# A change to a kernel

A Trainium2 kernel in Tile for eight cores. Each change is traced through the code before it is run; then its result is given, and at the end why.

## The inputs

From the reference program:

~~~python
kernel_name = 'mk_prb_d2_jaxref_r8_de883c'
~~~

The reference program's inputs, by name, type and shape, before any split over the cores:

~~~text
L0_attn_x: bfloat16 [32, 256, 128]
L0_attn_Wq: bfloat16 [128, 128]
L0_attn_bq: bfloat16 [128]
L0_attn_Wk: bfloat16 [128, 128]
L0_attn_bk: bfloat16 [128]
L0_attn_Wv: bfloat16 [128, 128]
L0_attn_bv: bfloat16 [128]
L0_attn_Wo: bfloat16 [128, 128]
L0_attn_bo: bfloat16 [128]
L0_ffn_gate_w: bfloat16 [8, 128]
L0_ffn_gate_b: bfloat16 [8]
L0_ffn_w1: bfloat16 [8, 512, 128]
L0_ffn_b1: bfloat16 [8, 512]
L0_ffn_w2: bfloat16 [8, 128, 512]
L0_ffn_b2: bfloat16 [8, 128]
L1_attn_W_qkv: bfloat16 [128, 384]
L1_attn_b_qkv: bfloat16 [384]
L1_attn_ln_w: bfloat16 [128]
L1_attn_ln_b: bfloat16 [128]
L1_ffn_shared_w1: bfloat16 [512, 128]
L1_ffn_shared_w2: bfloat16 [128, 512]
L1_ffn_experts_w1: bfloat16 [8, 512, 128]
L1_ffn_experts_w2: bfloat16 [8, 128, 512]
L1_ffn_gate_w: bfloat16 [8, 128]
~~~

## The kernel

This version passes the check below. Lines that stand in the diff are not repeated here, as marked.

~~~python
# ... lines 1 to 3 stand in the diff
from concourse.kernels.custom_comms.mesh import tile_mesh_allgather_device
BF = mybir.dt.bfloat16
HF = mybir.dt.float16
F32 = mybir.dt.float32
ALU = mybir.AluOpType
ACT = mybir.ActivationFunctionType
# ... lines 10 to 15 stand in the diff
        "L0_ffn_w1": (ALL, None, None),
# ... lines 17 to 108 stand in the diff
                V.bn_stats(out=stt[:, i, :], in_=src[:, i, :])
                V.bn_aggr(out=mv[:, i, :], in_=stt[:, i, :])
            rs = wk.tile([128, 8], F32, name="rs", tag="rs")
            S.activation(out=rs[:], in_=mv[:, :, 1], func=ACT.Sqrt, bias=epst[:])
# ... lines 113 to 138 stand in the diff
        b1T = sb.tile([128, 32], F32, name="b1T")
# ... lines 140 to 218 stand in the diff
                    b = 2 * bp + b2
                    for g in range(2):
                        T.matmul(out=sp[:, g, b2, :], lhsT=kre[64 * g:64 * g + 64, b, 128 * kh:128 * kh + 128],
                                 rhs=qbd[64 * g:64 * g + 64, b, :, :], start=True, stop=True)
                S.activation(out=E[kh][:, 2 * bp:2 * bp + 2, :].rearrange("p b (g c) -> p g b c", g=2), in_=sp[:], func=ACT.Exp)
# ... lines 224 to 342 stand in the diff
~~~

## The check

Each version is built for the chip and then run in the instruction-level simulator with its race detector on. The run must end, and the outputs must be finite and agree with the reference within bounds. A version can fail by a data race, a semaphore race, a deadlock, NaN or inf, wrong values, a read of memory that it has not written, or a refusal by the build. The simulator fills memory that was never written with NaN and refuses most reads of bytes that still belong to an earlier tile. Tile gives a tile its slot at its first write; tiles of one tag take their slots in the order in which the code first writes them, while other ready work may be reordered; a deadlock over slots is found when the kernel is built.

## Change 1, to the kernel above

~~~diff
--- before.py
+++ after.py
@@ -1,3 +1,4 @@
+import contextlib
 import numpy as np
 import concourse.bass as bass
 from concourse import mybir
@@ -10,6 +11,7 @@
 AX = mybir.AxisListType
 RG = [list(range(8))]
 ALL = ("core_a", "core_b", "hbm")
+CAP = 64
 def input_shard_spec():
     return {
         "L0_attn_x": (None, ALL, None),
@@ -17,92 +19,104 @@
         "L0_ffn_w2": (ALL, None, None),
         "L1_ffn_experts_w1": (ALL, None, None),
         "L1_ffn_experts_w2": (ALL, None, None),
-        "L1_ffn_shared_w1": (ALL, None),
-        "L1_ffn_shared_w2": (None, ALL),
     }
 def _consts():
     p = np.arange(128)
-    ident = np.eye(128, dtype=np.float32)
-    m8 = ((p[:, None] % 64) // 8 == np.arange(8)[None]).astype(np.float32)
-    m4 = ((p[:, None] % 32) // 8 == np.arange(4)[None]).astype(np.float32)
+    m8 = ((p[:, None] % 64) // 8 == np.arange(8)[None])
+    m4 = ((p[:, None] % 32) // 8 == np.arange(4)[None])
+    cf = np.concatenate([m8, m4, (p[:, None] % 64) + 1], axis=1).astype(np.float32)
+    ident = np.eye(128)
+    upper = p[:, None] < p[None]
+    iota = np.broadcast_to(np.arange(1, CAP + 1)[None], (128, CAP))
+    ch = np.concatenate([ident, upper, iota], axis=1).astype(np.float16)
     k, q = p[:, None], p[None]
     same = (k // 32 == q // 32)
-    own = (same & (k % 32 <= q % 32)).astype(np.float32) / 64.0
-    halo = (same & (k % 32 > q % 32)).astype(np.float32) / 64.0
-    cf = np.concatenate([ident, m8, m4], axis=1)
+    own = (same & (k % 32 <= q % 32)) / 64.0
+    halo = (same & (k % 32 > q % 32)) / 64.0
     hb = np.stack([halo * (c > 0) for c in range(8)])
-    return cf.astype(np.float32), own.astype(np.float32), hb.astype(np.float32)
+    return cf, ch, own.astype(np.float32), hb.astype(np.float32)
 def kernel(tc, ins, outs):
     nc = tc.nc
     V, S, G, T, D = nc.vector, nc.scalar, nc.gpsimd, nc.tensor, nc.sync
     full = lambda t: t[tuple(slice(None) for _ in t.shape)]
     ins = {k: full(v) for k, v in ins.items()}
     out = full(outs[0])
-    cf_np, own_np, halo_np = _consts()
+    cf_np, ch_np, own_np, halo_np = _consts()
     cf_d = nc.inline_tensor(cf_np, name="cf_tab")
+    ch_d = nc.inline_tensor(ch_np, name="ch_tab")
     own_d = nc.inline_tensor(own_np, name="own_tab")
     halo_d = nc.inline_tensor(halo_np, name="halo_tab")
-    pid = D.partition_id()
-    import contextlib
     st = contextlib.ExitStack()
     with st:
         sb = st.enter_context(tc.sbuf_pool(name="sb", bufs=1))
         wk = st.enter_context(tc.sbuf_pool(name="wk", bufs=2))
         ps = st.enter_context(tc.psum_pool(name="ps", bufs=2))
         dr = st.enter_context(tc.tile_pool(name="dr", bufs=1, space=bass.MemoryType.DRAM))
+        def pst(shape, dt=F32, tag="mm"):
+            return ps.tile(shape, dt, name="pt", tag=tag, bufs={"mm": 3, "sc": 2, "d": 1}[tag])
+        epst = sb.tile([128, 1], F32, name="epst")
+        V.memset(epst[:], 1e-5)
+        warm = sb.tile([128, 1], F32, name="warm")
+        S.activation(out=warm[:], in_=epst[:], func=ACT.Sqrt, bias=epst[:])
         x_sb = sb.tile([128, 8, 128], BF, name="x_sb")
-        D.dma_start(out=x_sb[:], in_=ins["L0_attn_x"].rearrange("(n b) s d -> (b s) n d", b=4) if False else ins["L0_attn_x"][:, :, :].flatten_outer_dims().rearrange("(n p) d -> p n d", p=128))
-        cf = sb.tile([128, 140], F32, name="cf")
+        xv = ins["L0_attn_x"].flatten_outer_dims().rearrange("(p j) d -> p j d", j=8)
+        D.dma_start(out=x_sb[:, 0:4, :], in_=xv[:, 0:4, :])
+        S.dma_start(out=x_sb[:, 4:8, :], in_=xv[:, 4:8, :])
+        ch = sb.tile([128, 256 + CAP], HF, name="ch")
+        D.dma_start(out=ch[:], in_=ch_d[:, :])
+        cf = sb.tile([128, 13], F32, name="cf")
         S.dma_start(out=cf[:], in_=cf_d[:, :])
         wnat = sb.tile([128, 4, 128], BF, name="wnat")
-        for i, n in enumerate(["Wq", "Wk", "Wv", "Wo"]):
-            (D if i % 2 else S).dma_start(out=wnat[:, i, :], in_=ins["L0_attn_" + n][:, :])
-        bqk = sb.tile([128, 2], BF, name="bqk")
+        for i, n in ((1, "Wk"), (2, "Wv"), (0, "Wq"), (3, "Wo")):
+            D.dma_start(out=wnat[:, i, :], in_=ins["L0_attn_" + n])
+        bqk = sb.tile([128, 4], BF, name="bqk")
+        D.dma_start(out=bqk[:, 1:2], in_=ins["L0_attn_bk"].unsqueeze(1))
         D.dma_start(out=bqk[:, 0:1], in_=ins["L0_attn_bq"].unsqueeze(1))
-        D.dma_start(out=bqk[:, 1:2], in_=ins["L0_attn_bk"].unsqueeze(1))
         rows = sb.tile([128, 5, 128], BF, name="rows")
-        def bcast(dst, src):
-            S.dma_start(out=dst, in_=src.unsqueeze(0).broadcast_to([128, src.shape[0]]))
-        bcast(rows[:, 0, :], ins["L0_attn_bv"][:])
-        bcast(rows[:, 1, :], ins["L0_attn_bo"][:])
-        bcast(rows[:, 2, :], ins["L1_attn_b_qkv"][256:384])
-        bcast(rows[:, 3, :], ins["L1_attn_ln_w"][:])
-        bcast(rows[:, 4, :], ins["L1_attn_ln_b"][:])
+        def bcast(q, dst, src):
+            q.dma_start(out=dst, in_=src.unsqueeze(0).broadcast_to([128, src.shape[0]]))
+        bcast(D, rows[:, 0, :], ins["L0_attn_bv"])
+        wl = sb.tile([128, 24, 128], BF, name="wl", tag="wl")
+        S.dma_start(out=wl[:, 0:4, :], in_=ins["L0_ffn_w1"].rearrange("e (n p) d -> p (e n) d", p=128))
+        S.dma_start(out=wl[:, 4:8, :], in_=ins["L0_ffn_w2"].rearrange("e d (n p) -> d (e n) p", p=128))
+        gnat = sb.tile([16, 128], BF, name="gnat")
+        D.dma_start(out=gnat[0:8, :], in_=ins["L0_ffn_gate_w"])
+        D.dma_start(out=gnat[8:16, :], in_=ins["L1_ffn_gate_w"])
         gb = sb.tile([128, 8], BF, name="gb")
-        bcast(gb[:], ins["L0_ffn_gate_b"][:])
-        gnat = sb.tile([16, 128], BF, name="gnat")
-        D.dma_start(out=gnat[0:8, :], in_=ins["L0_ffn_gate_w"][:, :])
-        D.dma_start(out=gnat[8:16, :], in_=ins["L1_ffn_gate_w"][:, :])
-        wqkv = sb.tile([128, 384], BF, name="wqkv")
-        D.dma_start(out=wqkv[:], in_=ins["L1_attn_W_qkv"][:, :])
-        bqkv = sb.tile([128, 2], BF, name="bqkv")
-        D.dma_start(out=bqkv[:], in_=ins["L1_attn_b_qkv"][0:256].rearrange("(n p) -> p n", p=128), allow_slow_non_contiguous=True)
+        bcast(D, gb[:], ins["L0_ffn_gate_b"])
         b1n = sb.tile([32, 128], BF, name="b1n")
         D.dma_start(out=b1n[:], in_=ins["L0_ffn_b1"].rearrange("e (n p) -> (e n) p", p=128))
-        b2n = sb.tile([8, 128], BF, name="b2n")
-        D.dma_start(out=b2n[:], in_=ins["L0_ffn_b2"][:, :])
+        b2p = sb.tile([128, 1024], BF, name="b2p")
+        G.memset(b2p[:].bitcast(F32), 0.0)
+        D.dma_start(out=b2p[0:1, :], in_=ins["L0_ffn_b2"].flatten().unsqueeze(0))
+        D.dma_start(out=wl[:, 8:12, :], in_=ins["L1_ffn_experts_w1"].rearrange("e (n p) d -> p (e n) d", p=128))
+        D.dma_start(out=wl[:, 12:16, :], in_=ins["L1_ffn_experts_w2"].rearrange("e d (n p) -> d (e n) p", p=128))
+        D.dma_start(out=wl[:, 16:20, :], in_=ins["L1_ffn_shared_w1"].rearrange("(n p) d -> p n d", p=128))
+        D.dma_start(out=wl[:, 20:24, :], in_=ins["L1_ffn_shared_w2"].rearrange("d (n p) -> d n p", p=128))
+        pid = D.partition_id()
+        wqkv = sb.tile([128, 384], BF, name="wqkv")
+        D.dma_start(out=wqkv[:], in_=ins["L1_attn_W_qkv"])
+        D.dma_start(out=bqk[:, 2:4], in_=ins["L1_attn_b_qkv"][0:256].rearrange("(n p) -> p n", p=128), allow_slow_non_contiguous=True)
         masks = sb.tile([128, 2, 128], F32, name="masks")
         D.dma_start(out=masks[:, 0, :], in_=own_d[:, :])
         D.dma_start(out=masks[:, 1, :], in_=halo_d[bass.ds(pid, 1), :, :].flatten_outer_dims())
-        wl = sb.tile([128, 17, 128], BF, name="wl", tag="wl")
-        S.dma_start(out=wl[:, 0:4, :], in_=ins["L0_ffn_w1"].rearrange("e (n p) d -> p (e n) d", p=128))
-        S.dma_start(out=wl[:, 4:8, :], in_=ins["L0_ffn_w2"].rearrange("e d (n p) -> d (e n) p", p=128))
-        S.dma_start(out=wl[:, 8:12, :], in_=ins["L1_ffn_experts_w1"].rearrange("e (n p) d -> p (e n) d", p=128))
-        S.dma_start(out=wl[:, 12:16, :], in_=ins["L1_ffn_experts_w2"].rearrange("e d (n p) -> d (e n) p", p=128))
-        shn = sb.tile([128, 2, 128], BF, name="shn")
-        S.dma_start(out=shn[0:64, 0, :], in_=ins["L1_ffn_shared_w1"][:, :])
-        S.dma_start(out=shn[:, 1, 0:64], in_=ins["L1_ffn_shared_w2"][:, :])
-        idf = cf[:, 0:128]
-        m8 = cf[:, 128:136]
-        m4 = cf[:, 136:140]
+        bcast(D, rows[:, 1, :], ins["L0_attn_bo"])
+        bcast(D, rows[:, 2, :], ins["L1_attn_b_qkv"][256:384])
+        bcast(D, rows[:, 3, :], ins["L1_attn_ln_w"])
+        bcast(D, rows[:, 4, :], ins["L1_attn_ln_b"])
+        idh = ch[:, 0:128]
+        upp = ch[:, 128:256]
+        iot = ch[:, 256:256 + CAP]
+        m8 = cf[:, 0:8]
+        m4 = cf[:, 8:12]
+        sl1 = cf[:, 12:13]
         idb = sb.tile([128, 128], BF, name="idb")
-        V.tensor_copy(out=idb[:], in_=idf)
-        def pst(shape, dt=F32, tag="mm", bufs=None):
-            kw = {} if bufs is None else {"bufs": bufs}
-            return ps.tile(shape, dt, name="pt", tag=tag, **kw)
-        epst = sb.tile([128, 1], F32, name="epst")
-        V.memset(epst[:], 1e-5)
-        def layernorm_stats(src, name):
+        V.tensor_copy(out=idb[:], in_=idh)
+        oneh = sb.tile([128, 128], HF, name="oneh")
+        G.memset(oneh[:], 1.0)
+        oneb = sb.tile([128, 128], BF, name="oneb")
+        G.memset(oneb[:], 1.0)
+        def stats(src, act_rsqrt=True):
             stt = wk.tile([128, 8, 6], F32, name="stt", tag="stt")
             mv = wk.tile([128, 8, 2], F32, name="mv", tag="mv")
             for i in range(8):
@@ -113,26 +127,66 @@
             V.reciprocal(out=rs[:], in_=rs[:])
             return mv, rs
         def norm_t(src, name):
-            mv, rs = layernorm_stats(src, name)
-            xn = sb.tile([128, 8, 128], F32, name="xn", tag="xnf")
-            for i in range(8):
-                V.tensor_scalar(out=xn[:, i, :], in0=src[:, i, :], scalar1=mv[:, i, 0:1], scalar2=rs[:, i:i + 1], op0=ALU.subtract, op1=ALU.mult)
-            xtf = sb.tile([128, 1024], F32, name="xtf", tag="xtf")
-            xtb = sb.tile([128, 1024], HF, name="xtb_" + name, tag="xtb" if name == "l0" else "wl")
+            mv, rs = stats(src)
+            xn = sb.tile([128, 8, 128], HF, name="xn", tag="xn")
+            xT = sb.tile([128, 1024], HF, name="xT", tag="xT")
+            xTv = xT[:].rearrange("d (p j) -> d p j", j=8)
             for h in range(2):
-                pt = pst([128, 512])
+                pt = pst([128, 4, 128], HF)
                 for i in range(4):
-                    T.transpose(out=pt[:, i * 128:(i + 1) * 128], in_=xn[:, h * 4 + i, :], identity=idf)
-                V.tensor_copy(out=xtf[:, h * 512:(h + 1) * 512], in_=pt[:])
-                S.copy(out=xtb[:, h * 512:(h + 1) * 512], in_=pt[:])
-            return xtf, xtb
-        xtf, xtb = norm_t(x_sb, "l0")
+                    j = 4 * h + i
+                    V.tensor_scalar(out=xn[:, j, :], in0=src[:, j, :], scalar1=mv[:, j, 0:1], scalar2=rs[:, j:j + 1], op0=ALU.subtract, op1=ALU.mult)
+                    T.transpose(out=pt[:, i, :], in_=xn[:, j, :], identity=idh)
+                if h == 0:
+                    S.copy(out=xTv[:, :, 0:4], in_=pt[:].rearrange("d j p -> d p j"))
+                else:
+                    V.tensor_copy(out=xTv[:, :, 4:8], in_=pt[:].rearrange("d j p -> d p j"))
+            return xn, xT
         wT = sb.tile([128, 4, 128], BF, name="wT")
-        pt = pst([128, 512], BF)
-        for i in range(4):
-            T.transpose(out=pt[:, i * 128:(i + 1) * 128], in_=wnat[:, i, :], identity=idb[:])
-        V.tensor_copy(out=wT[:].rearrange("p n d -> p (n d)"), in_=pt[:])
-        gT = sb.tile([128, 16], F32, name="gT")
+        for i in (1, 2, 0, 3):
+            pt = pst([128, 128], BF)
+            T.transpose(out=pt[:], in_=wnat[:, i, :], identity=idb[:])
+            S.copy(out=wT[:, i, :], in_=pt[:])
+        bf32 = sb.tile([128, 4], F32, name="bf32")
+        V.tensor_copy(out=bf32[:, 0:2], in_=bqk[:, 0:2])
+        xn0, xT0 = norm_t(x_sb, "l0")
+        kT = sb.tile([128, 1024], HF, name="kT", tag="kT")
+        for h in range(2):
+            hs = slice(h * 512, (h + 1) * 512)
+            pt = pst([128, 512])
+            T.matmul(out=pt[:], lhsT=wT[:, 1, :], rhs=xT0[:, hs], start=True, stop=True)
+            if h == 0:
+                S.activation(out=kT[:, hs], in_=pt[:], func=ACT.Identity, bias=bf32[:, 1:2])
+            else:
+                V.tensor_scalar(out=kT[:, hs], in0=pt[:], scalar1=bf32[:, 1:2], scalar2=None, op0=ALU.add)
+        kall = sb.tile([128, 8, 1024], HF, name="kall", tag="kall")
+        tile_mesh_allgather_device(tc, kall[:], kT[:], "R p f -> S p R f", replica_groups=RG)
+        vt = sb.tile([128, 8, 128], HF, name="vt", tag="vt")
+        for h in range(2):
+            pt = pst([128, 512])
+            for i in range(4):
+                T.matmul(out=pt[:, i * 128:(i + 1) * 128], lhsT=xT0[:, (4 * h + i) * 128:(4 * h + i + 1) * 128], rhs=wT[:, 2, :], start=True, stop=True)
+            V.tensor_tensor(out=vt[:, 4 * h:4 * h + 4, :], in0=pt[:].rearrange("p (i d) -> p i d", d=128), in1=rows[:, 0:1, :].broadcast_to([128, 4, 128]), op=ALU.add)
+        vall_d = dr.tile([8, 128, 1024], HF, name="vall_d")
+        tile_mesh_allgather_device(tc, vall_d[:], vt[:].rearrange("p n d -> p (n d)"), "R p f -> S R p f", replica_groups=RG)
+        qT = sb.tile([128, 1024], HF, name="qT", tag="qT")
+        for h in range(2):
+            hs = slice(h * 512, (h + 1) * 512)
+            pt = pst([128, 512])
+            T.matmul(out=pt[:], lhsT=wT[:, 0, :], rhs=xT0[:, hs], start=True, stop=True)
+            S.activation(out=qT[:, hs], in_=pt[:], func=ACT.Identity, bias=bf32[:, 0:1])
+        qbd = sb.tile([128, 32, 8, 32], HF, name="qbd", tag="qbd")
+        for j in range(8):
+            V.tensor_scalar(out=qbd[:, :, j, :], in0=qT[:].rearrange("p (b q) -> p b q", q=32), scalar1=m8[:, j:j + 1], scalar2=None, op0=ALU.mult)
+        wtl = sb.tile([128, 24, 128], BF, name="wtl")
+        for h in range(6):
+            pt = pst([128, 512], BF)
+            for i in range(4):
+                T.transpose(out=pt[:, i * 128:(i + 1) * 128], in_=wl[:, 4 * h + i, :], identity=idb[:])
+            S.copy(out=wtl[:, 4 * h:4 * h + 4, :].rearrange("p n d -> p (n d)"), in_=pt[:])
+        w0all = sb.tile([128, 8, 1024], BF, name="w0all")
+        tile_mesh_allgather_device(tc, w0all[:], wtl[:, 0:8, :].rearrange("p n d -> p (n d)"), "R p f -> S p R f", replica_groups=RG)
+        gT = sb.tile([128, 16], HF, name="gT")
         pt = pst([128, 16], BF)
         T.transpose(out=pt[:], in_=gnat[:], identity=idb[0:16, 0:16])
         V.tensor_copy(out=gT[:], in_=pt[:])
@@ -140,79 +194,68 @@
         pt = pst([128, 32], BF)
         T.transpose(out=pt[:], in_=b1n[:], identity=idb[0:32, 0:32])
         V.tensor_copy(out=b1T[:], in_=pt[:])
-        kT = sb.tile([128, 1024], HF, name="kT", tag="kT")
-        vt = sb.tile([128, 8, 128], HF, name="vt")
-        qT = sb.tile([128, 1024], HF, name="qT", tag="qT")
-        bf32 = sb.tile([128, 4], F32, name="bf32")
-        V.tensor_copy(out=bf32[:, 0:2], in_=bqk[:])
-        V.tensor_copy(out=bf32[:, 2:4], in_=bqkv[:])
-        for h in range(2):
-            pt = pst([128, 512])
-            T.matmul(out=pt[:], lhsT=wT[:, 1, :], rhs=xtb[:, h * 512:(h + 1) * 512], start=True, stop=True)
-            V.tensor_scalar(out=kT[:, h * 512:(h + 1) * 512], in0=pt[:], scalar1=bf32[:, 1:2], scalar2=None, op0=ALU.add)
-        kall = sb.tile([128, 8, 1024], HF, name="kall", tag="big0")
-        tile_mesh_allgather_device(tc, kall[:], kT[:], "R p f -> S p R f", replica_groups=RG)
-        for h in range(2):
-            pt = pst([128, 512])
-            for i in range(4):
-                T.matmul(out=pt[:, i * 128:(i + 1) * 128], lhsT=xtb[:, (4 * h + i) * 128:(4 * h + i + 1) * 128], rhs=wT[:, 2, :], start=True, stop=True)
-            V.tensor_tensor(out=vt[:, 4 * h:4 * h + 4, :], in0=pt[:].rearrange("p (i d) -> p i d", d=128), in1=rows[:, 0:1, :].broadcast_to([128, 4, 128]), op=ALU.add)
-        vall_d = dr.tile([8, 128, 1024], HF, name="vall_d")
-        tile_mesh_allgather_device(tc, vall_d[:], vt[:].rearrange("p n d -> p (n d)"), "R p f -> S R p f", replica_groups=RG)
-        vall = sb.tile([128, 2, 4, 1024], HF, name="vall", tag="vall")
-        for R in range(8):
-            for b4 in range(4):
-                (D if b4 % 2 else S).dma_start(out=vall[32 * (R % 4):32 * (R % 4) + 32, R // 4, b4, :], in_=vall_d[R, 32 * b4:32 * b4 + 32, :])
-        for h in range(2):
-            pt = pst([128, 512])
-            T.matmul(out=pt[:], lhsT=wT[:, 0, :], rhs=xtb[:, h * 512:(h + 1) * 512], start=True, stop=True)
-            S.activation(out=qT[:, h * 512:(h + 1) * 512], in_=pt[:], func=ACT.Identity, bias=bf32[:, 0:1])
-        qbd = sb.tile([128, 32, 8, 32], HF, name="qbd", tag="qbd")
-        for j in range(8):
-            V.tensor_scalar(out=qbd[:, :, j, :], in0=qT[:].rearrange("p (b q) -> p b q", q=32), scalar1=m8[:, j:j + 1], scalar2=None, op0=ALU.mult)
-        wtl = sb.tile([128, 16, 128], BF, name="wtl")
-        for h in range(4):
-            pt = pst([128, 512], BF)
-            for i in range(4):
-                T.transpose(out=pt[:, i * 128:(i + 1) * 128], in_=wl[:, 4 * h + i, :], identity=idb[:])
-            V.tensor_copy(out=wtl[:, 4 * h:4 * h + 4, :].rearrange("p n d -> p (n d)"), in_=pt[:])
-        shl = sb.tile([128, 2, 64], BF, name="shl")
-        pt = pst([128, 128], BF)
-        T.transpose(out=pt[:, 0:64], in_=shn[0:64, 0, :], identity=idb[0:64, 0:64])
-        V.tensor_copy(out=shl[:, 0, :], in_=pt[:, 0:64])
-        pt = pst([128, 128], BF)
-        T.transpose(out=pt[0:64, :], in_=shn[:, 1, 0:64], identity=idb[:])
-        sh2 = sb.tile([64, 128], BF, name="sh2")
-        V.tensor_copy(out=sh2[:], in_=pt[0:64, :])
-        w0all = sb.tile([128, 8, 1024], BF, name="w0all")
-        tile_mesh_allgather_device(tc, w0all[:], wtl[:, 0:8, :].rearrange("p n d -> p (n d)"), "R p f -> S p R f", replica_groups=RG)
-        w1all = sb.tile([128, 8, 1024], BF, name="w1all", tag="big0")
-        tile_mesh_allgather_device(tc, w1all[:], wtl[:, 8:16, :].rearrange("p n d -> p (n d)"), "R p f -> S p R f", replica_groups=RG)
-        shall = sb.tile([128, 8, 64], BF, name="shall")
-        tile_mesh_allgather_device(tc, shall[:], shl[:, 0, :], "R p f -> S p R f", replica_groups=RG)
-        sh2d = dr.tile([8, 64, 128], BF, name="sh2d")
-        tile_mesh_allgather_device(tc, sh2d[:], sh2[:], "R p f -> S R p f", replica_groups=RG)
-        sh2all = sb.tile([128, 4, 128], BF, name="sh2all")
-        D.dma_start(out=sh2all[:], in_=sh2d[:].rearrange("(n r) p d -> (r p) n d", r=2) if False else sh2d[:].flatten_outer_dims().rearrange("(n p) d -> p n d", p=128))
-        def gate_logits(xtf, col, dst):
+        V.tensor_copy(out=bf32[:, 2:4], in_=bqk[:, 2:4])
+        def gate_logits(xT, col):
             pt = pst([128, 64])
-            for i in range(8):
-                T.matmul(out=pt[:, i * 8:(i + 1) * 8], lhsT=xtf[:, i * 128:(i + 1) * 128], rhs=gT[:, col:col + 8], start=True, stop=True)
+            xTs = xT[:].rearrange("d (p j) -> d j p", j=8)
+            for j in range(8):
+                T.matmul(out=pt[:, j * 8:(j + 1) * 8], lhsT=xTs[:, j, :], rhs=gT[:, col:col + 8], start=True, stop=True)
             return pt
-        pt = gate_logits(xtf, 0, None)
+        def route(selh, gsz, name, gates=None):
+            pt = pst([128, 8, 8])
+            T.matmul(out=pt[:].rearrange("p j e -> p (j e)"), lhsT=upp, rhs=selh[:].rearrange("p j e -> p (j e)"), start=True, stop=(gsz == 1))
+            if gsz == 2:
+                sv = selh[:].rearrange("p (a t) e -> p a t e", t=2)
+                pv = pt[:].rearrange("p (a t) e -> p a t e", t=2)
+                T.matmul(out=pv[:, :, 1, :], lhsT=oneh[:], rhs=sv[:, :, 0, :], start=False, stop=True)
+            ng = 2 if gates is not None else 1
+            pe = sb.tile([128, 2, 8, 8], HF, name="pe_" + name, tag="pe")
+            V.scalar_tensor_tensor(out=pe[:, 0, :, :], in0=pt[:], scalar=1.0, in1=selh[:], op0=ALU.add, op1=ALU.mult)
+            if gates is not None:
+                V.tensor_copy(out=pe[:, 1, :, :], in_=gates[:])
+            tp = pst([64, 2, 128], HF)
+            ts = sb.tile([64, 2, 128], HF, name="ts_" + name, tag="ts")
+            for k in range(ng):
+                T.transpose(out=tp[:, k, :], in_=pe[:, k, :, :].rearrange("p j e -> p (j e)"), identity=idh)
+            V.tensor_copy(out=ts[:, 0:ng, :], in_=tp[:, 0:ng, :])
+            return pe, ts, ng
+        def rows_bcast(ts, ng, gsz, dst, name):
+            rd = dr.tile([ng, 8, 8, 128], HF, name="rd_" + name)
+            for k in range(ng):
+                D.dma_start(out=rd[k], in_=ts[:, k, :])
+                for h in range(2):
+                    src = rd[k].rearrange("(a h t) e c -> h a t e c", h=2, t=gsz)[h]
+                    D.dma_start(out=dst[k][64 * h:64 * h + 64, :], in_=src.flatten().unsqueeze(0).broadcast_to([64, 4096]) if False else
+                                src.rearrange("a t e c -> a (t e c)").unsqueeze(0).broadcast_to([64, 8 // (2 * gsz), gsz * 1024]))
+        pt = gate_logits(xT0, 0)
         lg = sb.tile([128, 8, 8], F32, name="lg")
         V.tensor_tensor(out=lg[:], in0=pt[:].rearrange("p (i e) -> p i e", e=8), in1=gb[:].unsqueeze(1).broadcast_to([128, 8, 8]), op=ALU.add)
         mx = sb.tile([128, 8], F32, name="mx")
         V.tensor_reduce(out=mx[:], in_=lg[:], axis=AX.X, op=ALU.max)
-        g0 = sb.tile([128, 8, 8], F32, name="g0")
-        V.tensor_tensor(out=g0[:], in0=lg[:], in1=mx[:].unsqueeze(2).broadcast_to([128, 8, 8]), op=ALU.is_equal)
+        sel0 = sb.tile([128, 8, 8], HF, name="sel0")
+        V.tensor_tensor(out=sel0[:], in0=lg[:], in1=mx[:].unsqueeze(2).broadcast_to([128, 8, 8]), op=ALU.is_equal)
+        pe0, ts0, _ = route(sel0, 2, "l0")
+        P0 = sb.tile([128, 8, 8, CAP], HF, name="P0", tag="P0")
+        pb0 = sb.tile([128, 4096], HF, name="pb0", tag="pb0")
+        rows_bcast(ts0, 1, 2, [pb0], "l0")
+        for j in range(8):
+            V.tensor_tensor(out=P0[:, j, :, :], in0=iot.unsqueeze(1).broadcast_to([128, 8, CAP]),
+                            in1=pe0[:, 0, j, :].unsqueeze(2).broadcast_to([128, 8, CAP]), op=ALU.is_equal)
         kre = sb.tile([128, 32, 256], HF, name="kre", tag="kre")
         for r in range(8):
             V.tensor_copy(out=kre[:, :, 32 * r:32 * r + 32], in_=kall[:, r, :].rearrange("p (b s) -> p b s", s=32))
+        vall = sb.tile([128, 2, 4, 1024], HF, name="vall", tag="vall")
+        for R in range(8):
+            D.dma_start(out=vall[32 * (R % 4):32 * (R % 4) + 32, R // 4, :, :], in_=vall_d[R].rearrange("(b4 s) f -> s b4 f", s=32))
+        w1all = sb.tile([128, 8, 1024], BF, name="w1all", tag="kall")
+        tile_mesh_allgather_device(tc, w1all[:], wtl[:, 8:16, :].rearrange("p n d -> p (n d)"), "R p f -> S p R f", replica_groups=RG)
         R_sb = sb.tile([128, 2, 512], BF, name="R_sb")
-        E = [sb.tile([128, 32, 512], BF, name=f"E{kh}") for kh in range(2)]
+        E = [sb.tile([128, 32, 512], BF, name=f"E{kh}", tag=f"E{kh}") for kh in range(2)]
+        vv = vall[:].rearrange("p k b4 (i d) -> p k b4 i d", d=128)
+        x1 = sb.tile([128, 8, 128], F32, name="x1")
+        hT = [sb.tile([128, 4, 1024], HF, name=f"hT{kh}") for kh in range(2)]
         for kh in range(2):
-            dps = pst([128, 512], tag="d", bufs=1)
+            dps = pst([128, 512], tag="d")
             for bp in range(16):
                 sp = pst([128, 2, 2, 256], tag="sc")
                 for b2 in range(2):
@@ -224,119 +267,180 @@
                 for b2 in range(2):
                     b = 2 * bp + b2
                     T.matmul(out=dps[:], lhsT=idb[:], rhs=E[kh][:, b, :], start=(b == 0), stop=(b == 31))
-            rf = wk.tile([128, 512], F32, name="rf", tag="rf")
+            rf = wk.tile([128, 512], F32, name="rf", tag="rf", bufs=1)
             V.reciprocal(out=rf[:], in_=dps[:])
             V.tensor_copy(out=R_sb[:, kh, :], in_=rf[:])
             for q in range(8):
                 V.tensor_tensor(out=E[kh][:, 4 * q:4 * q + 4, :].bitcast(HF), in0=E[kh][:, 4 * q:4 * q + 4, :],
                                 in1=R_sb[:, kh:kh + 1, :].broadcast_to([128, 4, 512]), op=ALU.mult)
-        vv = vall[:].rearrange("p k b4 (i d) -> p k b4 i d", d=128)
-        x1 = sb.tile([128, 8, 128], F32, name="x1")
-        for i in range(8):
-            hp = pst([128, 4, 128], tag="mm")
-            for b4 in range(4):
-                b = 4 * i + b4
-                for kh in range(2):
+            for i in range(8):
+                hp = pst([128, 4, 128])
+                for b4 in range(4):
+                    b = 4 * i + b4
                     for g in range(4):
                         T.matmul(out=hp[32 * g:32 * g + 32, b4, :], lhsT=vv[:, kh, b4, i, 32 * g:32 * g + 32],
-                                 rhs=E[kh][:, b, 128 * g:128 * g + 128].bitcast(HF), start=(kh == 0), stop=(kh == 1), tile_position=(0, 32 * g))
-            hT = wk.tile([128, 4, 4, 32], HF, name="hT", tag="hT")
-            for j in range(4):
-                V.tensor_scalar(out=hT[:, j, :, :], in0=hp[:].rearrange("p b (h q) -> p b h q", q=32)[:, :, j, :], scalar1=m4[:, j:j + 1], scalar2=None, op0=ALU.mult)
-            op = pst([128, 128], tag="mm")
-            for j in range(4):
-                T.matmul(out=op[:], lhsT=hT[:, j, :, :].rearrange("p b q -> p (b q)"), rhs=wT[:, 3, :], start=(j == 0), stop=(j == 3))
-            V.tensor_tensor(out=x1[:, i, :], in0=op[:], in1=rows[:, 1, :], op=ALU.add)
-            V.tensor_tensor(out=x1[:, i, :], in0=x1[:, i, :], in1=x_sb[:, i, :], op=ALU.add)
-        b2p = pst([128, 128])
-        def ffn(xt, wall, func, bias, acc, gates, w1=None, w2=None, ne=8):
-            for e in range(ne):
-                h = wk.tile([128, 4, 1024], BF, name="h", tag="h", bufs=1)
+                                 rhs=E[kh][:, b, 128 * g:128 * g + 128].bitcast(HF), start=True, stop=True, tile_position=(0, 32 * g))
+                V.tensor_tensor(out=hT[kh][:].rearrange("p h (i b q) -> p h i b q", q=32, b=4)[:, :, i, :, :],
+                                in0=hp[:].rearrange("p b (h q) -> p h b q", q=32),
+                                in1=m4.unsqueeze(2).unsqueeze(3).broadcast_to([128, 4, 4, 32]), op=ALU.mult)
+        xp0 = sb.tile([128, 8, 4, CAP], HF, name="xp0", tag="xp0")
+        for a in range(4):
+            pt = pst([128, 512])
+            for t in range(2):
+                T.matmul(out=pt[:], lhsT=xn0[:, 2 * a + t, :], rhs=P0[:, 2 * a + t, :, :].rearrange("p e s -> p (e s)"), start=(t == 0), stop=(t == 1))
+            V.tensor_copy(out=xp0[:, :, a, :], in_=pt[:].rearrange("d (e s) -> d e s", s=CAP))
+        y0 = sb.tile([128, 8, 2, 128], HF, name="y0", tag="y0")
+        for e in range(8):
+            h0 = wk.tile([128, 4, 256], BF, name="h0", tag="h0")
+            for hp_ in range(2):
+                pt = pst([128, 2, 256])
+                for k in range(2):
+                    hb = 2 * hp_ + k
+                    T.matmul(out=pt[:, k, :], lhsT=w0all[:, e, hb * 128:(hb + 1) * 128], rhs=xp0[:, e, :, :].rearrange("d a s -> d (a s)"), start=True, stop=True)
+                for k in range(2):
+                    hb = 2 * hp_ + k
+                    S.activation(out=h0[:, hb, :], in_=pt[:, k, :], func=ACT.Relu, bias=b1T[:, e * 4 + hb:e * 4 + hb + 1])
+            pt = pst([128, 2, 128])
+            for a in range(2):
+                T.matmul(out=pt[:, a, :], lhsT=oneb[:], rhs=b2p[:, e * 128:(e + 1) * 128], start=True, stop=False)
                 for hb in range(4):
-                    pp = pst([128, 1024], tag="sc")
-                    for n in range(2):
-                        lw = wall[:, e, hb * 128:(hb + 1) * 128] if w1 is None else w1(hb)
-                        T.matmul(out=pp[:, n * 512:(n + 1) * 512], lhsT=lw, rhs=xt[:, n * 512:(n + 1) * 512], start=True, stop=True)
-                    if bias is not None:
-                        S.activation(out=h[:, hb, :], in_=pp[:], func=func, bias=bias[:, e * 4 + hb:e * 4 + hb + 1])
-                    else:
-                        S.activation(out=h[:, hb, :], in_=pp[:], func=func)
-                for i in range(8):
-                    yp = pst([128, 128], tag="mm")
-                    for hb in range(4):
-                        rw = wall[:, e, 512 + hb * 128:512 + (hb + 1) * 128] if w2 is None else w2(hb)
-                        T.matmul(out=yp[:], lhsT=h[:, hb, i * 128:(i + 1) * 128], rhs=rw, start=(hb == 0), stop=(hb == 3 and bias is None))
-                    if bias is not None:
-                        T.matmul(out=yp[:], lhsT=ones[0:1, :], rhs=b2r[0:1, e * 128:(e + 1) * 128], start=False, stop=True)
-                    if gates is None:
-                        V.tensor_tensor(out=acc[:, i, :], in0=yp[:], in1=acc[:, i, :], op=ALU.add)
-                    else:
-                        V.scalar_tensor_tensor(out=acc[:, i, :], in0=yp[:], scalar=gates[:, i, e:e + 1], in1=acc[:, i, :], op0=ALU.mult, op1=ALU.add)
-        ones = sb.tile([1, 128], BF, name="ones")
-        V.memset(ones[:], 1.0)
-        b2r = sb.tile([1, 1024], BF, name="b2r")
-        D.dma_start(out=b2r[:], in_=ins["L0_ffn_b2"].flatten().unsqueeze(0))
-        ffn(xtb, w0all, ACT.Relu, b1T, x1, g0)
-        xtf2, xtb2 = norm_t(x1, "l1")
-        pt = gate_logits(xtf2, 8, None)
+                    T.matmul(out=pt[:, a, :], lhsT=h0[:, hb, a * 128:(a + 1) * 128], rhs=w0all[:, e, 512 + hb * 128:512 + (hb + 1) * 128], start=False, stop=(hb == 3))
+            V.tensor_copy(out=y0[:, e, :, :], in_=pt[:])
+        PT0 = sb.tile([128, 4096], HF, name="PT0", tag="PT0")
+        V.tensor_scalar(out=PT0[:], in0=pb0[:], scalar1=sl1, scalar2=None, op0=ALU.is_equal)
+        PTv = PT0[:].rearrange("p (a t e c) -> p a t e c", a=2, t=2, e=8)
+        bo32 = rows[:, 1:2, :].broadcast_to([128, 4, 128])
+        for a in range(2):
+            pp = [pst([128, 2, 128]) for h in range(2)]
+            for t in range(2):
+                for e in range(8):
+                    for h in range(2):
+                        T.matmul(out=pp[h][:, t, :], lhsT=PTv[64 * h:64 * h + 64, a, t, e, :], rhs=y0[64 * h:64 * h + 64, e, a, :], start=(e == 0), stop=(e == 7))
+            for h in range(2):
+                js = slice(4 * a + 2 * h, 4 * a + 2 * h + 2)
+                V.tensor_tensor(out=x1[:, js, :], in0=pp[h][:], in1=rows[:, 1:2, :].broadcast_to([128, 2, 128]), op=ALU.add)
+        V.tensor_tensor(out=x1[:], in0=x1[:], in1=x_sb[:], op=ALU.add)
+        for h in range(2):
+            pt = pst([128, 4, 128])
+            for i in range(4):
+                j = 4 * h + i
+                n = 0
+                for kh in range(2):
+                    for hh in range(4):
+                        T.matmul(out=pt[:, i, :], lhsT=hT[kh][:, hh, :].rearrange("k (p j) -> k j p", j=8)[:, j, :], rhs=wT[:, 3, :], start=(n == 0), stop=(n == 7))
+                        n += 1
+            V.tensor_tensor(out=x1[:, 4 * h:4 * h + 4, :], in0=pt[:], in1=x1[:, 4 * h:4 * h + 4, :], op=ALU.add)
+        xn1, xT1 = norm_t(x1, "l1")
+        pt = gate_logits(xT1, 8)
         lg2 = sb.tile([128, 8, 8], F32, name="lg2")
         V.tensor_copy(out=lg2[:].rearrange("p i e -> p (i e)"), in_=pt[:])
-        m8t = sb.tile([128, 8, 8], F32, name="m8t")
+        mx8 = sb.tile([128, 8, 8], F32, name="mx8")
         for i in range(8):
-            V.max(out=m8t[:, i, :], in_=lg2[:, i, :])
-        ex = sb.tile([128, 8, 8], F32, name="ex")
-        V.tensor_tensor(out=ex[:], in0=lg2[:], in1=m8t[:, :, 0:1].broadcast_to([128, 8, 8]), op=ALU.subtract)
-        S.activation(out=ex[:], in_=ex[:], func=ACT.Exp)
-        sel = sb.tile([128, 8, 8], F32, name="sel")
-        V.tensor_tensor(out=sel[:], in0=lg2[:], in1=m8t[:, :, 1:2].broadcast_to([128, 8, 8]), op=ALU.is_ge)
-        V.tensor_tensor(out=ex[:], in0=ex[:], in1=sel[:], op=ALU.mult)
-        dn = sb.tile([128, 8], F32, name="dn")
-        V.tensor_reduce(out=dn[:], in_=ex[:], axis=AX.X, op=ALU.add)
-        V.reciprocal(out=dn[:], in_=dn[:])
-        V.tensor_tensor(out=ex[:], in0=ex[:], in1=dn[:].unsqueeze(2).broadcast_to([128, 8, 8]), op=ALU.mult)
-        kv1 = sb.tile([128, 2, 1024], BF, name="kv1", tag="vall")
-        q1 = sb.tile([128, 1024], BF, name="q1", tag="qT")
-        for h in range(2):
-            for w, dst in ((0, q1[:, h * 512:(h + 1) * 512]), (1, kv1[:, 0, h * 512:(h + 1) * 512])):
+            V.max(out=mx8[:, i, :], in_=lg2[:, i, :])
+        sel1 = sb.tile([128, 8, 8], HF, name="sel1")
+        V.tensor_tensor(out=sel1[:], in0=lg2[:], in1=mx8[:, :, 1:2].broadcast_to([128, 8, 8]), op=ALU.is_ge)
+        d12 = sb.tile([128, 8], F32, name="d12")
+        V.tensor_tensor(out=d12[:], in0=mx8[:, :, 0], in1=mx8[:, :, 1], op=ALU.add)
+        gt = sb.tile([128, 8, 8], F32, name="gt")
+        V.tensor_scalar(out=gt[:], in0=lg2[:], scalar1=2.0, scalar2=None, op0=ALU.mult)
+        V.tensor_tensor(out=gt[:], in0=gt[:], in1=d12[:].unsqueeze(2).broadcast_to([128, 8, 8]), op=ALU.subtract)
+        S.activation(out=gt[:], in_=gt[:], func=ACT.Tanh, scale=0.5)
+        V.tensor_scalar(out=gt[:], in0=gt[:], scalar1=0.5, scalar2=0.5, op0=ALU.mult, op1=ALU.add)
+        V.tensor_tensor(out=gt[:], in0=gt[:], in1=sel1[:], op=ALU.mult)
+        pe1, ts1, _ = route(sel1, 1, "l1", gates=gt)
+        B1 = sb.tile([128, 16384], HF, name="B1", tag="E1")
+        B0 = sb.tile([128, 16384], HF, name="B0", tag="E0")
+        pb1, gb1 = B1[:, 0:4096], B1[:, 4096:8192]
+        rows_bcast(ts1, 2, 1, [pb1, gb1], "l1")
+        P1 = B1[:, 8192:12288].rearrange("p (j e s) -> p j e s", j=8, e=8)
+        xp1 = B1[:, 12288:16384].rearrange("p (e a s) -> p e a s", e=8, a=8)
+        PT1 = B0[:, 0:4096]
+        y1 = B0[:, 4096:8192].rearrange("p (e a d) -> p e a d", e=8, a=4)
+        for j in range(8):
+            V.tensor_tensor(out=P1[:, j, :, :], in0=iot.unsqueeze(1).broadcast_to([128, 8, CAP]),
+                            in1=pe1[:, 0, j, :].unsqueeze(2).broadcast_to([128, 8, CAP]), op=ALU.is_equal)
+            pt = pst([128, 512])
+            T.matmul(out=pt[:], lhsT=xn1[:, j, :], rhs=P1[:, j, :, :].rearrange("p e s -> p (e s)"), start=True, stop=True)
+            V.tensor_copy(out=xp1[:, :, j, :], in_=pt[:].rearrange("d (e s) -> d e s", s=CAP))
+        kv1 = sb.tile([128, 2, 1024], HF, name="kv1", tag="vall")
+        q1 = sb.tile([128, 1024], HF, name="q1", tag="qT")
+        for h in range(2):
+            hs = slice(h * 512, (h + 1) * 512)
+            for w, dst in ((1, kv1[:, 0, hs]), (0, q1[:, hs])):
                 pt = pst([128, 512])
-                T.matmul(out=pt[:], lhsT=wqkv[:, w * 128:(w + 1) * 128], rhs=xtb2[:, h * 512:(h + 1) * 512], start=True, stop=True)
+                T.matmul(out=pt[:], lhsT=wqkv[:, w * 128:(w + 1) * 128], rhs=xT1[:, hs], start=True, stop=True)
                 V.tensor_scalar(out=dst, in0=pt[:], scalar1=bf32[:, 2 + w:3 + w], scalar2=None, op0=ALU.add)
             pt = pst([128, 512])
             for i in range(4):
-                T.matmul(out=pt[:, i * 128:(i + 1) * 128], lhsT=xtb2[:, (4 * h + i) * 128:(4 * h + i + 1) * 128], rhs=wqkv[:, 256:384], start=True, stop=True)
-            V.tensor_tensor(out=kv1[:, 1, h * 512:(h + 1) * 512].rearrange("p (i d) -> p i d", d=128), in0=pt[:].rearrange("p (i d) -> p i d", d=128), in1=rows[:, 2:3, :].broadcast_to([128, 4, 128]), op=ALU.add)
-        kvd = dr.tile([8, 128, 2048], BF, name="kvd")
+                T.matmul(out=pt[:, i * 128:(i + 1) * 128], lhsT=xT1[:, (4 * h + i) * 128:(4 * h + i + 1) * 128], rhs=wqkv[:, 256:384], start=True, stop=True)
+            V.tensor_tensor(out=kv1[:, 1, hs].rearrange("p (i d) -> p i d", d=128), in0=pt[:].rearrange("p (i d) -> p i d", d=128), in1=rows[:, 2:3, :].broadcast_to([128, 4, 128]), op=ALU.add)
+        kvd = dr.tile([8, 128, 2048], HF, name="kvd")
         tile_mesh_allgather_device(tc, kvd[:], kv1[:].rearrange("p n d -> p (n d)"), "R p f -> S R p f", replica_groups=RG)
-        hal = sb.tile([128, 2, 1024], BF, name="hal", tag="qbd")
+        hal = sb.tile([128, 2, 1024], HF, name="hal", tag="qbd")
         D.dma_start(out=hal[:].rearrange("p n d -> p (n d)"), in_=kvd[bass.ds((pid + 7) % 8, 1), :, :].flatten_outer_dims())
-        mfull = masks
-        x2 = sb.tile([128, 8, 128], F32, name="x2", tag="xtf")
-        ao = sb.tile([128, 8, 128], F32, name="ao", tag="xnf")
+        x2 = sb.tile([128, 8, 128], F32, name="x2")
+        hs_ = B0[:, 8192:12288].bitcast(BF).rearrange("p (n t) -> p n t", n=4)
+        for hb in range(4):
+            pp = pst([128, 1024], tag="sc")
+            for n in range(2):
+                T.matmul(out=pp[:, n * 512:(n + 1) * 512], lhsT=wtl[:, 16 + hb, :], rhs=xT1[:, n * 512:(n + 1) * 512], start=True, stop=True)
+            S.activation(out=hs_[:, hb, :], in_=pp[:], func=ACT.Silu)
+        for h in range(2):
+            pt = pst([128, 4, 128])
+            for i in range(4):
+                for hb in range(4):
+                    T.matmul(out=pt[:, i, :], lhsT=hs_[:, hb, :].rearrange("k (p j) -> k j p", j=8)[:, 4 * h + i, :], rhs=wtl[:, 20 + hb, :], start=(hb == 0), stop=(hb == 3))
+            V.tensor_tensor(out=x2[:, 4 * h:4 * h + 4, :], in0=pt[:], in1=x1[:, 4 * h:4 * h + 4, :], op=ALU.add)
+        for e in range(8):
+            h1 = wk.tile([128, 4, 512], BF, name="h1", tag="h1")
+            for hp_ in range(2):
+                pp = pst([128, 2, 512], tag="sc")
+                for k in range(2):
+                    hb = 2 * hp_ + k
+                    T.matmul(out=pp[:, k, :], lhsT=w1all[:, e, hb * 128:(hb + 1) * 128], rhs=xp1[:, e, :, :].rearrange("d a s -> d (a s)"), start=True, stop=True)
+                S.activation(out=h1[:, 2 * hp_:2 * hp_ + 2, :], in_=pp[:], func=ACT.Silu)
+            pt = pst([128, 4, 128])
+            for a in range(4):
+                for hb in range(4):
+                    T.matmul(out=pt[:, a, :], lhsT=h1[:, hb, a * 128:(a + 1) * 128], rhs=w1all[:, e, 512 + hb * 128:512 + (hb + 1) * 128], start=(hb == 0), stop=(hb == 3))
+            V.tensor_copy(out=y1[:, e, :, :], in_=pt[:])
+        V.scalar_tensor_tensor(out=PT1, in0=pb1, scalar=sl1, in1=gb1, op0=ALU.is_equal, op1=ALU.mult)
+        aT = sb.tile([128, 1024], HF, name="aT", tag="kT")
         for i in range(8):
             sl = slice(i * 128, (i + 1) * 128)
-            sp = pst([128, 2, 128], tag="mm")
+            sp = pst([128, 2, 128])
             T.matmul(out=sp[:, 0, :], lhsT=kv1[:, 0, sl], rhs=q1[:, sl], start=True, stop=True)
             T.matmul(out=sp[:, 1, :], lhsT=hal[:, 0, sl], rhs=q1[:, sl], start=True, stop=True)
-            sm = wk.tile([128, 2, 128], BF, name="sm", tag="sm")
-            V.tensor_tensor(out=sm[:], in0=sp[:], in1=mfull[:], op=ALU.mult)
-            op = pst([128, 128], tag="mm")
-            T.matmul(out=op[:], lhsT=sm[:, 0, :], rhs=kv1[:, 1, sl], start=True, stop=False)
-            T.matmul(out=op[:], lhsT=sm[:, 1, :], rhs=hal[:, 1, sl], start=False, stop=True)
-            V.tensor_copy(out=ao[:, i, :], in_=op[:])
-        mv, rs = layernorm_stats(ao, "ao")
+            sm = wk.tile([128, 2, 128], HF, name="sm", tag="sm")
+            V.tensor_tensor(out=sm[:], in0=sp[:], in1=masks[:], op=ALU.mult)
+            op = pst([128, 128])
+            T.matmul(out=op[:], lhsT=kv1[:, 1, sl], rhs=sm[:, 0, :], start=True, stop=False)
+            T.matmul(out=op[:], lhsT=hal[:, 1, sl], rhs=sm[:, 1, :], start=False, stop=True)
+            V.tensor_copy(out=aT[:, sl], in_=op[:])
+        ao = sb.tile([128, 8, 128], HF, name="ao", tag="vt")
+        for h in range(2):
+            pt = pst([128, 4, 128], HF)
+            for i in range(4):
+                T.transpose(out=pt[:, i, :], in_=aT[:].rearrange("d (p j) -> d j p", j=8)[:, 4 * h + i, :], identity=idh)
+            V.tensor_copy(out=ao[:, 4 * h:4 * h + 4, :], in_=pt[:])
+        mv, rs = stats(ao)
+        an = sb.tile([128, 8, 128], F32, name="an")
         for i in range(8):
-            V.tensor_scalar(out=ao[:, i, :], in0=ao[:, i, :], scalar1=mv[:, i, 0:1], scalar2=rs[:, i:i + 1], op0=ALU.subtract, op1=ALU.mult)
-        V.tensor_tensor(out=ao[:], in0=ao[:], in1=rows[:, 3:4, :].broadcast_to([128, 8, 128]), op=ALU.mult)
-        V.tensor_tensor(out=ao[:], in0=ao[:], in1=rows[:, 4:5, :].broadcast_to([128, 8, 128]), op=ALU.add)
-        V.tensor_tensor(out=x2[:], in0=ao[:], in1=x1[:], op=ALU.add)
-        shf = shall[:].rearrange("p r f -> p (r f)")
-        ffn(xtb2, None, ACT.Silu, None, x2, None, w1=lambda hb: shf[:, hb * 128:(hb + 1) * 128], w2=lambda hb: sh2all[:, hb, :], ne=1)
-        ffn(xtb2, w1all, ACT.Silu, None, x2, ex)
-        ob = sb.tile([128, 1024], BF, name="ob", tag="kT")
-        V.tensor_copy(out=ob[:], in_=x2[:].rearrange("p n d -> p (n d)"))
-        oall = sb.tile([128, 8, 1024], BF, name="oall", tag="kre")
-        tile_mesh_allgather_device(tc, oall[:], ob[:], "R p f -> S p R f", replica_groups=RG)
-        ov = out.rearrange("(i b4) (r s) d -> r b4 s i d", b4=4, s=32)
+            V.tensor_scalar(out=an[:, i, :], in0=ao[:, i, :], scalar1=mv[:, i, 0:1], scalar2=rs[:, i:i + 1], op0=ALU.subtract, op1=ALU.mult)
+        V.tensor_tensor(out=an[:], in0=an[:], in1=rows[:, 3:4, :].broadcast_to([128, 8, 128]), op=ALU.mult)
+        V.tensor_tensor(out=an[:], in0=an[:], in1=rows[:, 4:5, :].broadcast_to([128, 8, 128]), op=ALU.add)
+        V.tensor_tensor(out=x2[:], in0=an[:], in1=x2[:], op=ALU.add)
+        PTw = PT1.rearrange("p (a e c) -> p a e c", a=4, e=8)
+        ob = sb.tile([128, 8, 128], BF, name="ob", tag="kT2")
+        for a in range(4):
+            pp = [pst([128, 128]) for h in range(2)]
+            for e in range(8):
+                for h in range(2):
+                    T.matmul(out=pp[h][:], lhsT=PTw[64 * h:64 * h + 64, a, e, :], rhs=y1[64 * h:64 * h + 64, e, a, :], start=(e == 0), stop=(e == 7))
+            for h in range(2):
+                V.tensor_tensor(out=ob[:, 2 * a + h, :], in0=pp[h][:], in1=x2[:, 2 * a + h, :], op=ALU.add)
+        od = dr.tile([8, 128, 1024], BF, name="od")
+        tile_mesh_allgather_device(tc, od[:], ob[:].rearrange("p n d -> p (n d)"), "R p f -> S R p f", replica_groups=RG)
+        ov = out.rearrange("b (r s8 j) d -> r b s8 (j d)", s8=4, j=8)
         for R in range(8):
-            for b4 in range(4):
-                (D if b4 % 2 else S).dma_start(out=ov[R, b4], in_=oall[32 * b4:32 * b4 + 32, R, :].rearrange("p (i d) -> p i d", d=128))
+            (D if R % 2 else S).dma_start(out=ov[R], in_=od[R].rearrange("(b s8) f -> b s8 f", s8=4))
~~~

### Trace

1. The diff in order, without judgement.
 - Header: `contextlib` imported, `CAP = 64`, and the two shared weights leave the shard spec, so each core reads them whole.
 - Tables: `ch` (fp16 identity, strict upper, iota) is new and `cf` shrinks to 13 columns.
 - PSUM: `pst` now gives 3 "mm", 2 "sc" and 1 "d" buffers.
 - Loads: x is read as `"(p j) d -> p j d"`, `wl` grows to 24 blocks, and `b2p`, `oneh`, `oneb` are new.
 - `norm_t` writes fp16 `xn` and `xT`. Gathers move, and `w1all` takes tag "kall".
 - Routing is new: `route`, `rows_bcast`, `P0`, `pb0`, `pe`, `ts`, DRAM tiles `rd_*`.
 - Attention: `hT` becomes two resident [128,4,1024] fp16 tiles.
 - Layer 0 experts: `xp0`, `y0`, `PT0`, `h0`.
 - Layer 1: `B0`, `B1` reuse tags "E0", "E1"; `x2`, `an`, `ob`, `h1` are new storage.
 - Output goes through DRAM tile `od`.

2. PSUM. `sp` is [128,2,2,256] fp32, or 4096 bytes, so two banks; two buffers take four. Three "mm" and one "d" make 3 + 4 + 1 = 8 banks. The Trainium skill's PSUM page gives 8 banks of 2 KiB, so this fits exactly.

3. Do row tiles meet in one bank? In the layer 0 combine, `pp[h]` receives `PTv[64 * h:64 * h + 64, ...]`. Row half 0 writes one tile and half 1 another. Each tile has its own bank, and the groups inside a tile (t = 0, then t = 1) run one after the other. In the scores, g selects a 512-word half of `sp`, a whole bank. No collision.

4. Does `route` accumulate properly? The first matmul starts and writes all 64 columns. For gsz 2, the second has `start=False` onto the columns with t = 1. Their written-bits are set, so it adds the count of the t = 0 tile. With `upp` as lhsT, output p counts earlier partitions; plus 1 and times sel gives positions from 1, or 0. `iot` runs 1..64, so 0 selects nothing. The two expert groups, 256 tokens top-1 and 128 tokens top-2, both average 32 per expert against 64 slots. Overflow depends on data not printed.

5. Layout of the combine. Row j = 4a + 2h + t is sent to partitions 64h..64h+63 by `"(a h t) e c -> h a t e c"`. For a = 0, h = 1, t = 1 that is j = 3, group 1. `y0[64:128, e, 0, :]` comes from `h0[:, hb, 0:128]`, whose second 64 columns are group 1. For a = 1, h = 1, t = 1 it is j = 7, group 3. These agree, as does `js`.

6. DMA shapes: `rd[k]` is [8,8,128] against `ts[:, k, :]` [64,128]; `dst` [64,4096] is fed by [64,2,2048]. The element counts agree, 8192 and 262144. Whether the builder demands equal shapes is not shown by the printed lines.

7. Is the gate right? `gt` is 2·lg − (m1 + m2), then 0.5 + 0.5·tanh(0.5·gt). For the winner this is sigmoid(m1 − m2), and for the second sigmoid(m2 − m1). Together they equal the old top-2 softmax.

8. Does SBUF hold it? Each tag in `sb` (bufs = 1) keeps its own slot, sized to the largest tile of that tag. Bytes per partition:
 - inputs and tables: `x_sb` 2048, `ch` 640, `wnat` 1024, `rows` 1280, `wl` 24·256 = 6144, `b2p` 2048, `wqkv` 768, `masks` 1024, `idb`/`oneh`/`oneb` 768, `wT` 1024, small ones about 740: about 17500.
 - `xn`, `xT`, "kT", "vt", "qT": 5·2048 = 10240, giving about 27750.
 - "kall", "qbd", `w0all`, "kre", "vall": 5·16384 = 81920, giving about 109650.
 - `wtl` 6144, `P0` 8·8·64·2 = 8192, `pb0` 8192, `R_sb` 2048, routing and small tiles about 1350: about 135600.
 - "E0" and "E1": 2·32768 = 65536, giving about 201100.
 - `x1` 4096: about 205200.
 - `hT`: 2 · 4·1024·2 = 16384, giving about 221600.
 - `xp0` 4096, `y0` 4096, `PT0` 8192, `x2` 4096, `an` 4096, `ob` 2048 under its own tag "kT2", small about 960: about 249200.
 - `wk`: `h1` 2·4096, `h0` 2·2048, `rf` 2048, `sm` 2·512, statistics about 576: about 15900.
 The total is about 265100 bytes.

9. The limit, by the Trainium skill's SBUF page, is 224 KiB per partition active, about 208 KiB = 212992 usable after the descriptor scratch. The total is about 52000 bytes above that, and above 229376 too.

10. Is the way of counting right? The old version must fit by it. Its large tags: five of 16384 ("big0", "vall", "qbd", `w0all`, "kre") 81920; E 65536; "xnf", "xtf", `x1` 12288; `wl` 4352; `wtl` 4096; ten of about 2048 (`x_sb`, "xtb", kT, vt, qT, `R_sb`, `b2r`, and the like) about 15000; other inputs about 9500; `wk` with `h` 8192, `rf` 4096, `hT` 2048, `sm` 1024 and statistics about 16000. That comes to about 209000, just under 212992, consistent with the passing version.

11. Could sharing save it? Tags reused are "kall", "E0", "E1", "vall", "qT", "kT", "vt", "qbd", each counted once above. `wl`, `kre`, `P0`, `pb0`, `PT0` and `hT` have no partner to share with. During the kh loop alone, both E tiles, both `hT`, `kre`, `qbd`, `vall`, `w0all` and "kall" already need 163840 bytes of reservations before all the rest, and nothing in the code closes a pool early, since every pool enters the one `ExitStack`.

12. Weighing: routing, layout, PSUM and gate arithmetic hold as traced; the DMA shapes stay open but would also be a build matter. The space overrun is certain on every schedule and is met before anything runs. The forecast is that the build will refuse the kernel for lack of SBUF space.

Verdict before the run: the build refuses it (chance of passing: 5 in 100).

### Result

The version was refused by the build.

~~~text
ValueError: Not enough space for pool "sb" with 243.3125 kb per partition, max_allocated=0 in MemoryType.SB. There was 207.8740234375 kb per partition left
Pool allocated at kernel.py:59
~~~

## Trying a fix

Steps 8 to 10 found it. The message's 243.3125 kb is "sb" alone (249152 bytes), 207.8740234375 kb is free; "wk" adds 15936 bytes, so 52225 or more must go. Step 11 missed partners: tiles with disjoint lifetimes can share "E0", "wl", "qbd" and "kre".

~~~diff
--- before.py
+++ after.py
@@ -236,10 +236,4 @@
         V.tensor_tensor(out=sel0[:], in0=lg[:], in1=mx[:].unsqueeze(2).broadcast_to([128, 8, 8]), op=ALU.is_equal)
         pe0, ts0, _ = route(sel0, 2, "l0")
-        P0 = sb.tile([128, 8, 8, CAP], HF, name="P0", tag="P0")
-        pb0 = sb.tile([128, 4096], HF, name="pb0", tag="pb0")
-        rows_bcast(ts0, 1, 2, [pb0], "l0")
-        for j in range(8):
-            V.tensor_tensor(out=P0[:, j, :, :], in0=iot.unsqueeze(1).broadcast_to([128, 8, CAP]),
-                            in1=pe0[:, 0, j, :].unsqueeze(2).broadcast_to([128, 8, CAP]), op=ALU.is_equal)
         kre = sb.tile([128, 32, 256], HF, name="kre", tag="kre")
         for r in range(8):
@@ -254,5 +248,5 @@
         vv = vall[:].rearrange("p k b4 (i d) -> p k b4 i d", d=128)
         x1 = sb.tile([128, 8, 128], F32, name="x1")
-        hT = [sb.tile([128, 4, 1024], HF, name=f"hT{kh}") for kh in range(2)]
+        hT = [sb.tile([128, 4, 1024], HF, name=f"hT{kh}", tag=("wl", "qbd")[kh]) for kh in range(2)]
         for kh in range(2):
             dps = pst([128, 512], tag="d")
@@ -284,5 +278,14 @@
                                 in0=hp[:].rearrange("p b (h q) -> p h b q", q=32),
                                 in1=m4.unsqueeze(2).unsqueeze(3).broadcast_to([128, 4, 4, 32]), op=ALU.mult)
-        xp0 = sb.tile([128, 8, 4, CAP], HF, name="xp0", tag="xp0")
+        C0 = sb.tile([128, 16384], HF, name="C0", tag="E0")
+        P0 = C0[:, 0:4096].rearrange("p (j e s) -> p j e s", j=8, e=8)
+        pb0 = C0[:, 4096:8192]
+        PT0 = C0[:, 8192:12288]
+        xp0 = C0[:, 12288:14336].rearrange("p (e a s) -> p e a s", e=8, a=4)
+        y0 = C0[:, 14336:16384].rearrange("p (e a d) -> p e a d", e=8, a=2)
+        rows_bcast(ts0, 1, 2, [pb0], "l0")
+        for j in range(8):
+            V.tensor_tensor(out=P0[:, j, :, :], in0=iot.unsqueeze(1).broadcast_to([128, 8, CAP]),
+                            in1=pe0[:, 0, j, :].unsqueeze(2).broadcast_to([128, 8, CAP]), op=ALU.is_equal)
         for a in range(4):
             pt = pst([128, 512])
@@ -290,5 +293,4 @@
                 T.matmul(out=pt[:], lhsT=xn0[:, 2 * a + t, :], rhs=P0[:, 2 * a + t, :, :].rearrange("p e s -> p (e s)"), start=(t == 0), stop=(t == 1))
             V.tensor_copy(out=xp0[:, :, a, :], in_=pt[:].rearrange("d (e s) -> d e s", s=CAP))
-        y0 = sb.tile([128, 8, 2, 128], HF, name="y0", tag="y0")
         for e in range(8):
             h0 = wk.tile([128, 4, 256], BF, name="h0", tag="h0")
@@ -307,7 +309,6 @@
                     T.matmul(out=pt[:, a, :], lhsT=h0[:, hb, a * 128:(a + 1) * 128], rhs=w0all[:, e, 512 + hb * 128:512 + (hb + 1) * 128], start=False, stop=(hb == 3))
             V.tensor_copy(out=y0[:, e, :, :], in_=pt[:])
-        PT0 = sb.tile([128, 4096], HF, name="PT0", tag="PT0")
-        V.tensor_scalar(out=PT0[:], in0=pb0[:], scalar1=sl1, scalar2=None, op0=ALU.is_equal)
-        PTv = PT0[:].rearrange("p (a t e c) -> p a t e c", a=2, t=2, e=8)
+        V.tensor_scalar(out=PT0, in0=pb0, scalar1=sl1, scalar2=None, op0=ALU.is_equal)
+        PTv = PT0.rearrange("p (a t e c) -> p a t e c", a=2, t=2, e=8)
         bo32 = rows[:, 1:2, :].broadcast_to([128, 4, 128])
         for a in range(2):
@@ -379,5 +380,5 @@
         hal = sb.tile([128, 2, 1024], HF, name="hal", tag="qbd")
         D.dma_start(out=hal[:].rearrange("p n d -> p (n d)"), in_=kvd[bass.ds((pid + 7) % 8, 1), :, :].flatten_outer_dims())
-        x2 = sb.tile([128, 8, 128], F32, name="x2")
+        x2 = sb.tile([128, 8, 128], F32, name="x2", tag="kre")
         hs_ = B0[:, 8192:12288].bitcast(BF).rearrange("p (n t) -> p n t", n=4)
         for hb in range(4):
@@ -425,5 +426,5 @@
             V.tensor_copy(out=ao[:, 4 * h:4 * h + 4, :], in_=pt[:])
         mv, rs = stats(ao)
-        an = sb.tile([128, 8, 128], F32, name="an")
+        an = sb.tile([128, 8, 128], F32, name="an", tag="wl")
         for i in range(8):
             V.tensor_scalar(out=an[:, i, :], in0=ao[:, i, :], scalar1=mv[:, i, 0:1], scalar2=rs[:, i:i + 1], op0=ALU.subtract, op1=ALU.mult)
~~~

C0 absorbs 32768 bytes; the two hT save 14336 net of the larger "wl" slot, x2 and an 8192: 55296 in all. "sb" then needs 193856 bytes, and with "wk" 209792 of about 212863. Each new tile is first written after its slot's former tile is last read in program order, so no slot deadlock follows. The unequal DMA shapes in rows_bcast and the expert overflow were hidden by this refusal and remain the main risks. Chance of passing: 62 in 100.

The patched version passed the check.

The pass confirms that the patched version fits and agrees with the reference; it was not run on a chip. The patch cures the fault. It keeps the routing and compaction, but gives up building `P0` and loading `pb0` before attention: both now wait for the last use of `E[0]`. The run tested the sharings together, so none is proven alone.

## Why change 1 failed

Pool "sb" has `bufs=1`, and every pool enters one `ExitStack`, so each tag reserves the size of its largest tile for the whole kernel. In this kernel, which passes no `offset=`, tiles share a slot only where the code gives them one tag. The rule is in the code's tags, and the message's total bears it out. Before the change these lines had fewer resident tiles: `hT` rotated in `wk`, and "xtf" and "xnf" also served `x2` and `ao`.

On a chip. The build refuses this version, so no program exists and nothing reaches a chip.

The trace in hindsight. The cause was reached. Step 8 decided it: its "about 249200" for "sb" matches the 249152 bytes refused, and the limit in step 9 is close to the space reported.

Step 10 is false in "ten of about 2048": the old code has seven such tiles (`x_sb`, "xtb", "kT", `vt`, "qT", `R_sb`, `b2r`), 14336 bytes. The tiles left to "other inputs about 9500" come to about 12000. The corrected total, about 210500, still lies under the limit.

Step 11 is false in "Tags reused are", as a full list: "xn", "xT", "pe" and "ts" are reused too, through `norm_t` and `route`. They were counted once, so the sum stands. Its "have no partner to share with" holds only for the tags as written: in the patched version `hT[0]` and `an` take "wl", `x2` takes "kre", and `P0`, `pb0` and `PT0` are parts of `C0` in "E0".

The DMA shapes left open in step 6 are settled: the patched version keeps the body of `rows_bcast` and was built. The overflow of 64 slots in step 4 rested on data not printed; `CAP` is unchanged, and the passing run agrees with the reference.

To carry over. To carry over, for a `bufs=1` pool that lives to the end and whose tiles pass no `bufs=` or `offset=` of their own: when a change adds resident tiles to it, add up one slot per tag at its largest tile, add what the other open SBUF pools reserve, and compare the sum with the usable bytes per partition before tracing anything else.
